# Replacing dictionary-driven namespaces, semaphore, credit and DRAM tensor declarations with explicit attribute assignments

A Trainium2 kernel in raw Bass, reviewed for correctness before it was run.

## The reference

~~~python
import numpy as np
import jax
import jax.numpy as jnp
def _softmax(x, axis=-1):
    return jax.nn.softmax(x, axis=axis)
def _gelu(x):
    return jax.nn.gelu(x, approximate=True)
def _silu(x):
    return jax.nn.silu(x)
def _sigmoid(x):
    return jax.nn.sigmoid(x)
def _layernorm(x, axis=-1, eps=1e-05):
    m = jnp.mean(x, axis=axis, keepdims=True)
    v = jnp.var(x, axis=axis, keepdims=True)
    return (x - m) / jnp.sqrt(v + eps)
def _scatter_add(tgt, idx, src, axis=0):
    return tgt.at[idx].add(src)
def _segment_sum(src, seg, n):
    return jax.ops.segment_sum(src, seg, n)
kernel_name = 'mk_gnn_resnorm_d2_gnn_r32_1728c5'
def setup_inputs(seed: int=0):
    np.random.seed(seed)
    _w = jnp.asarray
    def _rec_inputs():
        import jax
        import jax.numpy as jnp
        _gk = jax.random.key(seed)
        x = -0.000202 + 1 * jax.random.normal(jax.random.fold_in(_gk, 1), (3125, 64), jnp.float32)
        _s = jax.random.randint(jax.random.fold_in(_gk, 2), (50000,), 0, 3125, jnp.int32)
        _d = jax.random.randint(jax.random.fold_in(_gk, 3), (50000,), 0, 3125, jnp.int32)
        _loop = jnp.arange(3125, dtype=jnp.int32)
        src = jnp.concatenate([_s, _d, _loop])
        dst = jnp.concatenate([_d, _s, _loop])
        _o = jnp.argsort(dst, stable=True)
        src = src[_o]
        dst = dst[_o]
        edge_attr_32 = -5.16925e-05 + 1.00005 * jax.random.normal(jax.random.fold_in(_gk, 12), (103125, 32), jnp.float32)
        return (x, src, dst, edge_attr_32)
    x, src, dst, edge_attr_32 = _rec_inputs()
    def _L0_gnn_setup():
        import jax, jax.numpy as jnp
        import numpy as np
        N_NODES = 3125
        N_EDGES = 100000
        EDGE_OUT = 32
        HID = 128
        NODE_OUT = 64
        N_GRAPHS = 16
        key = jax.random.key(seed)
        ks = jax.random.split(key, 9)
        x = jax.random.normal(ks[0], (N_NODES, 64), dtype=jnp.float32)
        edge_index = jax.random.randint(ks[1], (2, N_EDGES), 0, N_NODES, dtype=jnp.int64)
        edge_attr = jax.random.normal(ks[2], (N_EDGES, EDGE_OUT), dtype=jnp.float32)
        u = jax.random.normal(ks[3], (N_GRAPHS, 1), dtype=jnp.float32)
        batch = jnp.sort(jax.random.randint(ks[4], (N_NODES,), 0, N_GRAPHS, dtype=jnp.int64))
        d_in = 3 * EDGE_OUT + 1
        W1 = jax.random.normal(ks[5], (d_in, HID), dtype=jnp.float32) / np.sqrt(d_in)
        b1 = jnp.zeros((HID,), dtype=jnp.float32)
        W2 = jax.random.normal(ks[6], (HID, NODE_OUT), dtype=jnp.float32) / np.sqrt(HID)
        b2 = jnp.zeros((NODE_OUT,), dtype=jnp.float32)
        return {'x': x, 'edge_index': edge_index, 'edge_attr': edge_attr, 'u': u, 'batch': batch, 'W1': W1, 'b1': b1, 'W2': W2, 'b2': b2}
    _L0_gnn_all = _L0_gnn_setup()
    _L0_gnn_in = {k: v for k, v in _L0_gnn_all.items() if k in ('u', 'W1', 'b1', 'W2', 'b2')}
    del _L0_gnn_all
    def _L1_gnn_setup():
        import jax, jax.numpy as jnp
        import numpy as np
        N_NODES = 50000
        N_EDGES = 50000
        C = 64
        EDGE_H = 64
        RAW_EDGE = 32
        NUM_LAYERS = 3
        NEG_SLOPE = 0.2
        def _gatv2_layer(x, src, dst, e_proj, Wl, bl, Wr, br, att, bias, n_nodes):
            xl = x @ Wl + bl
            xr = x @ Wr + br
            e = xl[src] + xr[dst] + e_proj
            e = jnp.where(e > 0, e, NEG_SLOPE * e)
            s = e @ att
            m = jax.ops.segment_max(s, dst, num_segments=n_nodes)
            m = jnp.where(jnp.isfinite(m), m, 0.0)
            a = jnp.exp(s - m[dst])
            denom = jax.ops.segment_sum(a, dst, num_segments=n_nodes)
            alpha = a / (denom[dst] + 1e-16)
            out = jax.ops.segment_sum(xl[src] * alpha[:, None], dst, num_segments=n_nodes)
            return out + bias
        key = jax.random.key(seed)
        ks = jax.random.split(key, 16)
        inp = {'x': jax.random.normal(ks[0], (N_NODES, C), dtype=jnp.float32), 'edge_index': jax.random.randint(ks[1], (2, N_EDGES), 0, N_NODES, dtype=jnp.int64), 'edge_attr': jax.random.normal(ks[2], (N_EDGES, RAW_EDGE), dtype=jnp.float32), 'W_emb': jax.random.normal(ks[3], (RAW_EDGE, EDGE_H), dtype=jnp.float32) * RAW_EDGE ** (-0.5), 'b_emb': jnp.zeros((EDGE_H,), dtype=jnp.float32), 'Wl': jax.random.normal(ks[4], (NUM_LAYERS, C, C), dtype=jnp.float32) * C ** (-0.5), 'bl': jnp.zeros((NUM_LAYERS, C), dtype=jnp.float32), 'Wr': jax.random.normal(ks[5], (NUM_LAYERS, C, C), dtype=jnp.float32) * C ** (-0.5), 'br': jnp.zeros((NUM_LAYERS, C), dtype=jnp.float32), 'We': jax.random.normal(ks[6], (NUM_LAYERS, EDGE_H, C), dtype=jnp.float32) * EDGE_H ** (-0.5), 'att': jax.random.normal(ks[7], (NUM_LAYERS, C), dtype=jnp.float32) * C ** (-0.5), 'bias': jnp.zeros((NUM_LAYERS, C), dtype=jnp.float32)}
        return inp
    _L1_gnn_all = _L1_gnn_setup()
    _L1_gnn_in = {k: v for k, v in _L1_gnn_all.items() if k in ('W_emb', 'b_emb', 'Wl', 'bl', 'Wr', 'br', 'We', 'att', 'bias')}
    del _L1_gnn_all
    return {'x': x, 'src': src, 'dst': dst, 'edge_attr_32': edge_attr_32, 'L0_gnn_u': _L0_gnn_in['u'], 'L0_gnn_W1': _L0_gnn_in['W1'], 'L0_gnn_b1': _L0_gnn_in['b1'], 'L0_gnn_W2': _L0_gnn_in['W2'], 'L0_gnn_b2': _L0_gnn_in['b2'], 'L1_gnn_W_emb': _L1_gnn_in['W_emb'], 'L1_gnn_b_emb': _L1_gnn_in['b_emb'], 'L1_gnn_Wl': _L1_gnn_in['Wl'], 'L1_gnn_bl': _L1_gnn_in['bl'], 'L1_gnn_Wr': _L1_gnn_in['Wr'], 'L1_gnn_br': _L1_gnn_in['br'], 'L1_gnn_We': _L1_gnn_in['We'], 'L1_gnn_att': _L1_gnn_in['att'], 'L1_gnn_bias': _L1_gnn_in['bias']}
def reference(x, src, dst, edge_attr_32, L0_gnn_u, L0_gnn_W1, L0_gnn_b1, L0_gnn_W2, L0_gnn_b2, L1_gnn_W_emb, L1_gnn_b_emb, L1_gnn_Wl, L1_gnn_bl, L1_gnn_Wr, L1_gnn_br, L1_gnn_We, L1_gnn_att, L1_gnn_bias):
    import jax
    import jax.numpy as jnp
    def _L0_gnn_ref(x, edge_index, edge_attr, u, batch, W1, b1, W2, b2):
        import jax, jax.numpy as jnp
        import numpy as np
        N_NODES = 3125
        N_EDGES = 100000
        EDGE_OUT = 32
        HID = 128
        NODE_OUT = 64
        N_GRAPHS = 16
        N = x.shape[0]
        row = edge_index[0]
        seg_sum = jax.ops.segment_sum(edge_attr, row, num_segments=N)
        seg_max = jax.ops.segment_max(edge_attr, row, num_segments=N)
        cnt = jax.ops.segment_sum(jnp.ones((edge_attr.shape[0], 1), edge_attr.dtype), row, num_segments=N)
        seg_mean = seg_sum / jnp.maximum(cnt, 1.0)
        seg_max = jnp.where(cnt > 0, seg_max, 0.0)
        h = jnp.concatenate([seg_sum, seg_max, seg_mean, u[batch]], axis=1)
        h = jax.nn.relu(h @ W1 + b1)
        return h @ W2 + b2
    def _L1_gnn_ref(x, edge_index, edge_attr, W_emb, b_emb, Wl, bl, Wr, br, We, att, bias):
        import jax, jax.numpy as jnp
        import numpy as np
        N_NODES = 50000
        N_EDGES = 50000
        C = 64
        EDGE_H = 64
        RAW_EDGE = 32
        NUM_LAYERS = 3
        NEG_SLOPE = 0.2
        def _gatv2_layer(x, src, dst, e_proj, Wl, bl, Wr, br, att, bias, n_nodes):
            xl = x @ Wl + bl
            xr = x @ Wr + br
            e = xl[src] + xr[dst] + e_proj
            e = jnp.where(e > 0, e, NEG_SLOPE * e)
            s = e @ att
            m = jax.ops.segment_max(s, dst, num_segments=n_nodes)
            m = jnp.where(jnp.isfinite(m), m, 0.0)
            a = jnp.exp(s - m[dst])
            denom = jax.ops.segment_sum(a, dst, num_segments=n_nodes)
            alpha = a / (denom[dst] + 1e-16)
            out = jax.ops.segment_sum(xl[src] * alpha[:, None], dst, num_segments=n_nodes)
            return out + bias
        n = x.shape[0]
        edge_h = edge_attr @ W_emb + b_emb
        loop = jnp.arange(n, dtype=edge_index.dtype)
        src = jnp.concatenate([edge_index[0], loop])
        dst = jnp.concatenate([edge_index[1], loop])
        mean_eh = jnp.mean(edge_h, axis=0)
        edge_h_full = jnp.concatenate([edge_h, jnp.broadcast_to(mean_eh, (n, EDGE_H))], axis=0)
        h = x
        for l in range(NUM_LAYERS):
            e_proj = edge_h_full @ We[l]
            h = _gatv2_layer(h, src, dst, e_proj, Wl[l], bl[l], Wr[l], br[l], att[l], bias[l], n)
            if l < NUM_LAYERS - 1:
                h = jax.nn.relu(h)
        return h
    edge_index = jnp.stack([src, dst])
    batch0 = jnp.zeros((3125,), jnp.int32)
    x = _layernorm(x + _L0_gnn_ref(x, edge_index, edge_attr_32, L0_gnn_u, batch0, L0_gnn_W1, L0_gnn_b1, L0_gnn_W2, L0_gnn_b2), axis=-1)
    x = _layernorm(x + _L1_gnn_ref(x, edge_index, edge_attr_32, L1_gnn_W_emb, L1_gnn_b_emb, L1_gnn_Wl, L1_gnn_bl, L1_gnn_Wr, L1_gnn_br, L1_gnn_We, L1_gnn_att, L1_gnn_bias), axis=-1)
    return x
_drawn_inputs = setup_inputs
def setup_inputs(seed=0):
    import zlib
    import numpy as np
    out = dict(_drawn_inputs(seed))
    spreads = {'L0_gnn_b1': (0.0, 0.289),
     'L0_gnn_b2': (0.0, 0.1),
     'L1_gnn_b_emb': (0.0, 0.8),
     'L1_gnn_bl': (0.0, 0.1),
     'L1_gnn_br': (0.0, 2.0),
     'L1_gnn_bias': (0.0, 0.1)}
    factors = {'L0_gnn_u': 3.019, 'L1_gnn_W_emb': 8.0, 'L1_gnn_Wr': 8.0, 'L1_gnn_We': 8.0}
    for name, (base, spread) in spreads.items():
        noise = np.random.default_rng([zlib.crc32(name.encode()), seed]).standard_normal(out[name].shape)
        drawn = base * np.exp(spread * noise) if base else spread * noise
        out[name] = jnp.asarray(drawn.astype(out[name].dtype))
    for name, factor in factors.items():
        out[name] = (out[name] * factor).astype(out[name].dtype)
    return out
~~~

## The kernel before

This version passed the check below.

Parts that the change does not touch are left out, as marked.

~~~python
from contextlib import ExitStack
from types import SimpleNamespace
import concourse.bass as bass
import concourse.mybir as mybir
F32, BF16, I32, U32 = mybir.dt.float32, mybir.dt.bfloat16, mybir.dt.int32, mybir.dt.uint32
ALU, ACT, AX = mybir.AluOpType, mybir.ActivationFunctionType, mybir.AxisListType
ENG = mybir.EngineType
P = 128
NODES, EDGES = 3125, 103125
EC, C, HID, LAYERS = 32, 64, 128, 3
G = 24
NG = 34
T = G * NG
ROWS = T * P
NT = 25
NPAD = NT * P
ACCW = NPAD + P
LO = 64
HI = NPAD // LO
HL = HI + LO
RW = EC + 1
QUARTERS = 4
STEPS = T // QUARTERS // 4
QROWS = ROWS // QUARTERS
BAT = 8
SC = C + 2
BIG = 1e30
NEG_SLOPE, EPS, DEN_EPS = 0.2, 1e-5, 1e-16
WIN = "node ids lie in [0, 3125]"
def b3(ap, n):
    return ap[:, :, None].to_broadcast([ap.shape[0], ap.shape[1], n])
def rep(ap, n):
    return ap[:, None, :].to_broadcast([ap.shape[0], n, ap.shape[1]])
def alone(eng, k):
    eng.sem_inc(k.passed, 1)
def chain(eng, sem):
    count = [0]
    def run(ins):
        count[0] += 1
        ins.then_inc(sem, 1)
        eng.wait_ge(sem, count[0])
    return run
def setup(nc, k, d):
    with ExitStack() as c:
        def sb(name, shape, dt=F32):
            return c.enter_context(nc.sbuf_tensor(name, shape, dt))
        def sem(name):
            return c.enter_context(nc.semaphore(name))
        iota_i = sb("iota_i", [P, P], I32)
        hi_i, lo_i = sb("hi_i", [P, T], I32), sb("lo_i", [P, T], I32)
        dst_i = sb("dst_i", [P, T], I32)
        dstg_i = sb("dstg_i", [G, NG * P], I32)
        last_i = sb("last_i", [1, T], I32)
        last_f, single = sb("last_f", [1, T]), sb("single", [1, T])
        dst_f = sb("dst_f", [P, T])
        emb4, embx = sb("emb4", [C, P]), sb("embx", [C, C + 1])
        we = sb("we", [C, LAYERS, C])
        ids_in, weights_in = sem("ids_in"), sem("weights_in")
        pool_step, dve_step, const_ready = sem("setup_pool"), sem("setup_dve"), sem("const_ready")
        dstf_ready, base_ready, emb_ready, wc_ready = sem("dstf_ready"), sem("base_ready"), sem("emb_ready"), sem("wc_ready")
        zero_ready, zero_out = sem("zero_ready"), sem("zero_out")
        base_ps = [c.enter_context(nc.psum_tensor(f"base_ps{h}", [P, 512], F32)) for h in range(2)]
        wc_ps = c.enter_context(nc.psum_tensor("wc_ps", [P, 512], F32))
        wx_ps = c.enter_context(nc.psum_tensor("wx_ps", [P, 512], F32))
        block = c.enter_context(nc.Block())
        @block.sync
        def _(sp):
            sp.dma_start(k.src_i[:], d.src).then_inc(ids_in, 16)
            sp.dma_start(dst_i[:], d.dst).then_inc(ids_in, 16)
            sp.dma_start(dstg_i[:], d.dstg).then_inc(ids_in, 16)
            sp.dma_start(last_i[:], d.dst[P - 1:P, :]).then_inc(ids_in, 16)
            sp.dma_start(k.base_i[:], d.dst[0:1, :]).then_inc(ids_in, 16)
            sp.dma_start(k.x[:], d.x).then_inc(weights_in, 16)
            sp.dma_start(k.w1[0:97, :], d.w1).then_inc(weights_in, 16)
            sp.dma_start(k.w1[97:98, :], d.b1[None, :]).then_inc(weights_in, 16)
            sp.dma_start(k.w2[:], d.w2).then_inc(weights_in, 16)
            sp.dma_start(k.b2[:], d.b2.partition_broadcast(P)).then_inc(weights_in, 16)
            sp.dma_start(k.u[:], d.u[0].partition_broadcast(P)).then_inc(weights_in, 16)
            sp.dma_start(k.att_all[:], d.att.partition_broadcast(P)).then_inc(weights_in, 16)
            sp.dma_start(k.bias_all[:], d.bias.partition_broadcast(P)).then_inc(weights_in, 16)
            sp.dma_start(k.wlr_all[0:C, :, 0:C], d.wl.rearrange("l c n -> c l n")).then_inc(weights_in, 16)
            sp.dma_start(k.wlr_all[0:C, :, C:2 * C], d.wr.rearrange("l c n -> c l n")).then_inc(weights_in, 16)
            sp.dma_start(k.wlr_all[C:C + 1, :, 0:C], d.bl[None]).then_inc(weights_in, 16)
            sp.dma_start(k.wlr_all[C:C + 1, :, C:2 * C], d.br[None]).then_inc(weights_in, 16)
            sp.dma_start(we[:], d.we.rearrange("l c n -> c l n")).then_inc(weights_in, 16)
            sp.wait_ge(zero_ready, 1)
            for q in range(QUARTERS):
                sp.dma_start(emb4[:, EC * q:EC * (q + 1)], d.wembt).then_inc(weights_in, 16)
            sp.dma_start(embx[:, C:C + 1], d.bemb).then_inc(weights_in, 16)
            sp.wait_ge(zero_ready, 2)
            sp.dma_start(d.xr_d[NPAD:NPAD + P, :], k.acc[:, 0:C]).then_inc(zero_out, 16)
            sp.wait_ge(zero_out, 16)
        @block.gpsimd
# ... lines 94 to 172 left out
def histogram(nc, k, d):
    with ExitStack() as c:
        def sb(name, shape, dt=F32):
            return c.enter_context(nc.sbuf_tensor(name, shape, dt))
        def sem(name):
            return c.enter_context(nc.semaphore(name))
# ... lines 179 to 183 left out
        cps = c.enter_context(nc.psum_tensor("counts_ps", [P, 512], F32))
        ops = c.enter_context(nc.psum_tensor("offset_ps", [P, 512], F32))
# ... lines 186 to 232 left out
def sort(nc, k, d):
    with ExitStack() as c:
        def sb(name, shape, dt=F32):
            return c.enter_context(nc.sbuf_tensor(name, shape, dt))
        def ps(name, dt=F32, n=512):
            return c.enter_context(nc.psum_tensor(name, [P, n], dt))
        def sem(name):
            return c.enter_context(nc.semaphore(name))
# ... lines 241 to 363 left out
def scan(nc, k, d):
    R = 3
    W = 4 * P
    with ExitStack() as c:
        def sb(name, shape, dt=F32):
            return c.enter_context(nc.sbuf_tensor(name, shape, dt))
        def ps(name):
            return c.enter_context(nc.psum_tensor(name, [P, W], F32))
        def sem(name):
            return c.enter_context(nc.semaphore(name))
# ... lines 374 to 524 left out
def nodes(nc, k, d):
    NF = 3 * EC + 2
    CH = [range(4 * c, min(4 * c + 4, NT)) for c in range((NT + 3) // 4)]
    with ExitStack() as c:
        def sb(name, shape, dt=F32):
            return c.enter_context(nc.sbuf_tensor(name, shape, dt))
        def ps(name):
            return c.enter_context(nc.psum_tensor(name, [P, 512], F32))
        def sem(name):
            return c.enter_context(nc.semaphore(name))
# ... lines 535 to 649 left out
def project(nc, k, d, s, l):
    with ExitStack() as c:
        pp = [c.enter_context(nc.psum_tensor(f"proj_ps{b}", [P, 512], F32)) for b in range(2)]
        CH = [range(4 * n, min(4 * n + 4, NT)) for n in range((NT + 3) // 4)]
        N = len(CH)
# ... lines 655 to 666 left out
        def _(dve):
# ... lines 668 to 670 left out
            for n, tiles in enumerate(CH):
                if n % 2 == 0:
                    w = len(tiles)
                    dve.wait_ge(s.projected, N * l + n + 1)
                    dve.tensor_copy(k.xlr[:, tiles[0]:tiles[0] + w, :],
                                    pp[0][:, 0:w * P].rearrange("p (i n) -> p i n", n=2 * C)).then_inc(s.rows_ready_v, 1)
        @block.tensor
        def _(pe):
            pe.wait_ge(s.weights_ready, l + 1)
            for n, tiles in enumerate(CH):
                if n >= 2:
                    if n % 2:
                        pe.wait_ge(s.rows_ready_a, (N // 2) * l + n // 2)
                    else:
                        pe.wait_ge(s.rows_ready_v, (N - N // 2) * l + n // 2)
                for j, i in enumerate(tiles):
                    mm = pe.matmul(pp[n % 2][:, j * P:(j + 1) * P], k.hT[0:C + 1, i * P:(i + 1) * P], k.wlr[:],
                                   start=True, stop=True, skip_group_check=True)
                mm.then_inc(s.projected, 1)
        @block.sync
        def _(sp):
            for n, tiles in enumerate(CH):
                if n % 2:
                    sp.wait_ge(s.rows_ready_a, (N // 2) * l + n // 2 + 1)
                else:
                    sp.wait_ge(s.rows_ready_v, (N - N // 2) * l + n // 2 + 1)
                t = slice(tiles[0], tiles[-1] + 1)
                for part, to in ((slice(0, C), d.xl_d), (slice(C, 2 * C), d.xr_d[0:NPAD, :])):
                    sp.dma_start(to.rearrange("(i p) n -> p i n", p=P)[:, t, :], k.xlr[:, t, part]).then_inc(s.rows_out, 16)
            sp.wait_ge(s.rows_out, 32 * N * (l + 1))
            alone(sp, k)
def finish(nc, k, d, s, l):
    CH = [range(4 * n, min(4 * n + 4, NT)) for n in range((NT + 3) // 4)]
    N = len(CH)
    with ExitStack() as c:
        def sb(name, shape, dt=F32):
            return c.enter_context(nc.sbuf_tensor(name, shape, dt))
        fp = [c.enter_context(nc.psum_tensor(f"fin_ps{b}", [P, 512], F32)) for b in range(2)]
        tp = [c.enter_context(nc.psum_tensor(f"hT_ps{b}", [P, 512], F32)) for b in range(2)]
# ... lines 710 to 713 left out
        STEPS_F = 15
        @block.tensor
        def _(pe):
            for n, tiles in enumerate(CH):
                if n >= 2:
                    pe.wait_ge(s.sums_copied, N * l + n - 1)
                for j, i in enumerate(tiles):
                    mm = pe.transpose(fp[n % 2][:, j * SC:(j + 1) * SC], k.acc[0:SC, i * P:(i + 1) * P], k.ident[0:SC, 0:SC])
                mm.then_inc(s.sums_turned, 1)
            pe.wait_ge(s.h_ready, l + 1)
            alone(pe, k)
            for n, tiles in enumerate(CH):
                if n >= 2:
                    pe.wait_ge(s.h_copied, N * l + n - 1)
                    alone(pe, k)
                for j, i in enumerate(tiles):
                    mm = pe.transpose(tp[n % 2][0:C, j * P:(j + 1) * P], k.h[:, i, :], k.ident[:])
                mm.then_inc(s.h_turned, 1)
        @block.scalar
        def _(act):
            act.wait_ge(s.pair_ready, l + 1)
            act.activation(w2[:], w2[:], ACT.Exp).then_inc(s.pair_exp, 1)
            for n, tiles in enumerate(CH):
                w = len(tiles) * P
                act.wait_ge(s.h_turned, N * l + n + 1)
                act.activation(k.hT[0:C, tiles[0] * P:tiles[0] * P + w], tp[n % 2][0:C, 0:w], ACT.Copy).then_inc(s.h_copied, 1)
        @block.vector
        def _(dve):
            done = [0]
            def step(ins):
                done[0] += 1
                ins.then_inc(s.finish_step, 1)
                dve.wait_ge(s.finish_step, STEPS_F * l + done[0])
            xl, xr = k.xlr[:, :, 0:C], k.xlr[:, :, C:2 * C]
            step(dve.tensor_tensor(el[:], xl, xr, ALU.add))
# ... lines 749 to 752 left out
            for n, tiles in enumerate(CH):
                w = len(tiles)
                dve.wait_ge(s.sums_turned, N * l + n + 1)
                dve.tensor_copy(sums[:, tiles[0]:tiles[0] + w, :],
                                fp[n % 2][:, 0:w * SC].rearrange("p (i n) -> p i n", n=SC)).then_inc(s.sums_copied, 1)
            dve.wait_ge(s.sums_copied, N * (l + 1))
            shift = sums[:, :, SC - 1]
            step(dve.tensor_tensor(top[:], shift, loop_s[:], ALU.max))
            dve.tensor_tensor(w2[:, 0, :], shift, top[:], ALU.subtract)
            dve.tensor_tensor(w2[:, 1, :], loop_s[:], top[:], ALU.subtract).then_inc(s.pair_ready, 1)
            dve.wait_ge(s.pair_exp, l + 1)
            step(dve.tensor_tensor(den[:], sums[:, :, C], w2[:, 0, :], ALU.mult))
            step(dve.scalar_tensor_tensor(den[:], den[:], DEN_EPS, w2[:, 1, :], ALU.add, ALU.add))
            step(dve.reciprocal(den[:], den[:]))
            step(dve.tensor_tensor(w2[:], w2[:], den[:, None, :].to_broadcast([P, 2, NT]), ALU.mult))
            step(dve.tensor_tensor(k.h[:], sums[:, :, 0:C], b3(w2[:, 0, :], C), ALU.mult))
            step(dve.tensor_tensor(el[:], xl, b3(w2[:, 1, :], C), ALU.mult))
            step(dve.tensor_tensor(k.h[:], k.h[:], el[:], ALU.add))
            step(dve.tensor_tensor(k.h[:], k.h[:], rep(k.bias[:], NT), ALU.add))
            step(dve.tensor_scalar(k.h[:], k.h[:], k.low[:, 0:1], None, ALU.max))
            assert done[0] == STEPS_F
            dve.sem_inc(s.h_ready, 1)
def output(nc, k, d):
    with ExitStack() as c:
        mean, var = (c.enter_context(nc.sbuf_tensor(n, [P, NT], F32)) for n in ("mean_o", "var_o"))
        dve_step, var_ready, std_ready, z_ready, out_done = (
            c.enter_context(nc.semaphore(n)) for n in ("out_dve", "var_o_ready", "std_o_ready", "z_ready", "out_done"))
        block = c.enter_context(nc.Block())
        full = NODES // P
        @block.vector
        def _(dve):
            step = chain(dve, dve_step)
            step(dve.tensor_tensor(k.x[:], k.x[:], k.h[:], ALU.add))
            norm(dve, step, k, k.x, k.h, mean, var, var_ready, std_ready, 1).then_inc(z_ready, 1)
        @block.scalar
        def _(act):
            act.wait_ge(var_ready, 1)
            act.activation(var[:], var[:], ACT.Sqrt).then_inc(std_ready, 1)
        @block.sync
        def _(sp):
            sp.wait_ge(z_ready, 1)
            sp.dma_start(d.out[0:full * P, :].rearrange("(i p) n -> p i n", p=P), k.h[:, 0:full, :]).then_inc(out_done, 16)
            sp.dma_start(d.out[full * P:NODES, :], k.h[0:NODES - full * P, full, :]).then_inc(out_done, 16)
            sp.wait_ge(out_done, 32)
CREDITS = dict(m_evacuated=2, e_used=2, e_ready=9, weighted=3, agg_evacuated=8, joined_all=1, window_done=1)
def edges(nc, k, d, s, l):
    R = 3
    SLOT = [(NG - r + R - 1) // R for r in range(R)]
    HALF = G // 2
    with ExitStack() as c:
        def sb(name, shape, dt=F32):
            return c.enter_context(nc.sbuf_tensor(name, shape, dt))
        def ps(name):
            return c.enter_context(nc.psum_tensor(name, [P, 512], F32))
        m = [sb(f"m{r}", [P, G, P]) for r in range(R)]
        mt = sb("mt", [P, G, P])
        xg = [sb(f"xg{r}", [P, G, C]) for r in range(R)]
        idx = [sb(f"idx{r}", [P, G], I32) for r in range(R)]
        xw = [sb(f"xw{r}", [P, G, C]) for r in range(R)]
        at = [sb(f"at{r}", [P, G // 4 * P]) for r in range(R)]
        e = sb("e", [P, G, C])
        score = [sb(f"score{r}", [P, G]) for r in range(R)]
        bar, last, first, run = sb("bar_e", [G, P]), sb("last", [G, P]), sb("first", [G, P]), sb("run_e", [G, P])
        ends, shift = sb("ends", [G, P]), sb("shift", [G, P])
        dif, wt, shift_out = sb("dif", [G, P + 1]), sb("wt", [G, P + 1]), sb("shift_out", [G, P])
        crow, cin_row, cin = sb("crow", [1, G + 1]), sb("cin_row", [1, G]), sb("cin", [G, 1])
        scale_d = sb("scale_d", [G, G])
        sw = sb("sw", [P, G, SC])
        rescale = sb("rescale", [SC, G])
        head = sb("head", [SC, G])
        m_ps = [ps(f"m_ps{b}") for b in range(2)]
        e_ps = [ps(f"e_ps{b}") for b in range(2)]
        agg_ps = [ps(f"agg_ps{b}") for b in range(2)]
        s_ps, w_ps = ps("s_ps"), ps("w_ps")
        st = s_ps[0:G, 0:P]
        cin_ps = s_ps[0:G, P:P + 1]
        top_row = w_ps[0:1, 0:G]
        wt_ps, sh_ps, res_ps = w_ps[:, 32:32 + G], w_ps[:, 64:64 + G], s_ps[0:SC, 256:256 + G]
        xr_windows = d.xr_d
        block = c.enter_context(nc.Block())
        def skewed(eng, a, b):
            if a:
                a(0, 0)
            with eng.Fori(0, (NG - 1) // R) as i:
# ... lines 837 to 848 left out
        def _(sp):
            def a(i, r):
                g = i * R + r
                for h in range(2):
# ... lines 853 to 855 left out
                    if h == 0:
                        sp.wait_ge(s.e_ready, N(i, r) * 3 + 3)
                        sp.dma_start(at[r][:], d.attrt[:, bass.ds(g * (G // 4 * P), G // 4 * P)]).then_inc(s.at_in[r], 16)
                    for j in range(HALF):
                        sp.dma_start(xw[r][:, h * HALF + j, :], xr_windows[bass.ds(base[j], P), :]).then_inc(s.xw_in[r], 16)
            skewed(sp, a, None)
        @block.gpsimd
        def _(pool):
            def a(i, r):
                g = i * R + r
                pool.wait_ge(s.weighted, N(i, r) + 1)
                alone(pool, k)
                pool.tensor_copy(idx[r][:], k.src_i[:, bass.ds(g * G, G)]).then_inc(s.idx_ready, 1)
                pool.wait_ge(s.idx_ready, N(i, r) + 1)
                alone(pool, k)
                for j in range(G):
# ... lines 872 to 876 left out
        def _(dve):
            def a(i, r):
                g, n = i * R + r, N(i, r)
                dve.wait_ge(s.agg_evacuated, n * 6 + 2)
                dve.tensor_tensor(m[r][:], rep(k.iota[:], G), b3(k.loc[:, bass.ds(g * G, G)], P), ALU.is_equal)\
                    .then_inc(s.m_ready, 1)
                dve.wait_ge(s.gathered[r], (nth(i, r) + 1) * (16 * G))
                for q in range(3):
                    dve.wait_ge(s.e_ready, n * 3 + q + 1 + 9)
                    dve.tensor_tensor(e[:, q * BAT:(q + 1) * BAT, :], e_ps[q % 2][:].rearrange("p (j n) -> p j n", n=C),
                                      xg[r][:, q * BAT:(q + 1) * BAT, :], ALU.add).then_inc(s.e_used, 1)
                dve.wait_ge(s.e_used, n * 3 + 3 + 2)
                dve.scalar_tensor_tensor(e[:], e[:], NEG_SLOPE, e[:], ALU.mult, ALU.max).then_inc(s.e_step, 1)
                dve.wait_ge(s.e_step, n * 2 + 1)
                dve.tensor_tensor(e[:], e[:], rep(k.att[:], G), ALU.mult).then_inc(s.e_step, 1)
                dve.wait_ge(s.e_step, n * 2 + 2)
                dve.tensor_reduce(score[r][:], e[:], AX.X, ALU.add).then_inc(s.score_ready, 1)
            def b(i, r):
                g, n = i * R + r, N(i, r)
                done = [0]
                ids = k.dstg[:, bass.ds(g * P, P)]
                def step(ins):
                    done[0] += 1
                    ins.then_inc(s.b_step, 1)
                    dve.wait_ge(s.b_step, n * 12 + done[0])
                step(dve.tensor_tensor(k.eq[:, 1:P], k.dstg[:, bass.ds(g * P + 1, P - 1)], k.dstg[:, bass.ds(g * P, P - 1)], ALU.is_equal))
                dve.tensor_scalar(bar[:], k.eq[:, 0:P], -1.0, BIG, ALU.add, ALU.mult)
                dve.tensor_scalar(last[:], k.eq[:, 1:P + 1], -1.0, 1.0, ALU.mult, ALU.add)
                step(dve.tensor_scalar(first[:], ids, k.dstg[:, bass.ds(g * P, 1)], -1.0, ALU.is_equal, ALU.add))
                dve.wait_ge(s.scores_turned, n + 1)
                dve.tensor_tensor_scan(run[:], bar[:], st, -BIG, ALU.add, ALU.max).then_inc(s.run_ready, 1)
                step(dve.tensor_copy(crow[:, 0:1], k.carry[:]))
                dve.wait_ge(s.top_turned, n + 1)
                step(dve.tensor_tensor_scan(crow[:, 1:G + 1], k.carry_b[:, bass.ds(g * G, G)], top_row, k.carry[:, 0:1],
                                            ALU.add, ALU.max))
                dve.tensor_tensor(cin_row[:], crow[:, 0:G], k.cont_b[:, bass.ds(g * G, G)], ALU.add).then_inc(s.cin_row_ready, 1)
                dve.tensor_copy(k.carry[:], crow[:, G:G + 1])
                step(dve.tensor_tensor(ends[:], run[:], last[:], ALU.mult))
                step(dve.tensor_tensor_scan(shift[:, ::-1], k.eq[:, 1:P + 1][:, ::-1], ends[:, ::-1], 0.0, ALU.mult, ALU.add))
                dve.wait_ge(s.cin_turned, n + 1)
                step(dve.tensor_copy(cin[:], cin_ps))
                step(dve.tensor_scalar(first[:], first[:], BIG, cin[:, 0:1], ALU.mult, ALU.add))
# ... lines 919 to 922 left out
                dve.sem_inc(s.dif_ready, 1)
                dve.wait_ge(s.weights_done, n + 1)
                step(dve.tensor_scalar(scale_d[:], k.ident[0:G, 0:G], wt[:, P:P + 1], None, ALU.mult))
                dve.sem_inc(s.scale_ready, 1)
                dve.wait_ge(s.weights_turned, n + 1)
                dve.wait_ge(s.agg_evacuated, n * 6 + 8)
                step(dve.tensor_copy(sw[:, :, C:SC], w_ps[:, 32:96].rearrange("p (a j) -> p j a", a=2)[:, 0:G, :]))
                assert done[0] == 12
                dve.tensor_tensor(sw[:, :, 0:C], xg[r][:], b3(sw[:, :, C], C), ALU.mult).then_inc(s.weighted, 1)
                base = []
                for h in range(2):
# ... lines 934 to 936 left out
                for j in range(G):
                    if j % 4 == 0:
                        dve.wait_ge(s.agg_evacuated, n * 6 + j // 4 + 1 + 8)
                    col = k.acc[0:SC, bass.ds(base[j], 1)]
                    dve.scalar_tensor_tensor(col, col, rescale[:, j:j + 1], head[:, j:j + 1], ALU.mult, ALU.add)\
                        .then_inc(s.joined, 1)
                    dve.wait_ge(s.joined, n * G + j + 1)
                dve.sem_inc(s.joined_all, 1)
            skewed(dve, a, b)
        @block.scalar
        def _(act):
            def a(i, r):
                n = N(i, r)
                for b in range(G // 4):
                    if b % 2 == 0:
                        act.wait_ge(s.e_ready, n * 3 + b // 2 + 7)
                    act.wait_ge(s.m_turned, n * 6 + b + 1)
                    act.activation(mt[:, 4 * b:4 * b + 4, :], m_ps[b % 2][:].rearrange("p (j n) -> p j n", n=P), ACT.Copy)\
                        .then_inc(s.m_evacuated, 1)
            def b(i, r):
                g, n = i * R + r, N(i, r)
                act.wait_ge(s.dif_ready, n + 1)
                act.activation(wt[:], dif[:], ACT.Exp).then_inc(s.weights_done, 1)
                act.wait_ge(s.scale_turned, n + 1)
                act.wait_ge(s.joined_all, n + 1)
                act.activation(rescale[:], res_ps, ACT.Copy)
                for h in range(2):
# ... lines 964 to 966 left out
                    for q in range(3):
                        b4 = 3 * h + q
                        act.wait_ge(s.agg_ready, n * 6 + b4 + 1)
                        out = agg_ps[b4 % 2]
                        act.activation(head[:, 4 * b4:4 * b4 + 4], out[0:SC, 0:512:P], ACT.Copy)
                        for j in range(4):
                            act.wait_ge(s.window_done, n * G + 4 * b4 + j + 1)
                            alone(act, k)
                            act.activation(k.acc[0:SC, bass.ds(base[4 * q + j] + 1, P - 1)],
                                           out[0:SC, j * P + 1:(j + 1) * P], ACT.Copy).then_inc(s.window_done, 1)
                        act.wait_ge(s.window_done, n * G + 4 * b4 + 5)
                        act.sem_inc(s.agg_evacuated, 1)
            skewed(act, a, b)
        @block.tensor
        def _(pe):
            def turn(r, n, b):
                pe.wait_ge(s.m_evacuated, n * 6 + b + 1)
                for j in range(4):
                    mm = pe.transpose(m_ps[b % 2][:, j * P:(j + 1) * P], m[r][:, 4 * b + j, :], k.ident[:])
                mm.then_inc(s.m_turned, 1)
            def add_up(i, r, q):
                n = N(i, r)
                if q == 0:
                    pe.wait_ge(s.at_in[r], (nth(i, r) + 1) * 16)
                    pe.wait_ge(s.xw_in[r], (nth(i, r) + 1) * (16 * G))
                pe.wait_ge(s.e_used, n * 3 + (2, 1, 3)[q])
                pe.wait_ge(s.m_evacuated, n * 6 + 2 * q + 4)
                out = e_ps[q % 2]
                for h in range(2):
# ... lines 996 to 998 left out
                for j in range(BAT):
                    mm = pe.matmul(out[:, j * C:(j + 1) * C], mt[:, q * BAT + j, :], xw[r][:, q * BAT + j, :],
                                   start=False, stop=(j == BAT - 1), skip_group_check=True)
                mm.then_inc(s.e_ready, 1)
            def a(i, r):
                n = N(i, r)
                pe.wait_ge(s.m_ready, n + 1)
                for b in range(4):
                    turn(r, n, b)
                add_up(i, r, 0)
                turn(r, n, 4)
                turn(r, n, 5)
                add_up(i, r, 1)
                add_up(i, r, 2)
            def b(i, r):
                n = N(i, r)
                pe.wait_ge(s.score_ready, n + 1)
                pe.transpose(st, score[r][:], k.ident[:]).then_inc(s.scores_turned, 1)
                pe.wait_ge(s.run_ready, n + 1)
                alone(pe, k)
                pe.transpose(top_row, run[:, P - 1:P], k.ident[0:G, 0:G]).then_inc(s.top_turned, 1)
                pe.wait_ge(s.cin_row_ready, n + 1)
                alone(pe, k)
                pe.matmul(cin_ps, cin_row[:], k.one[0:1, 0:1], start=True, stop=True, skip_group_check=True)\
                    .then_inc(s.cin_turned, 1)
                pe.wait_ge(s.weights_done, n + 1)
                alone(pe, k)
                pe.transpose(wt_ps, wt[:, 0:P], k.ident[0:G, 0:G])
                pe.transpose(sh_ps, shift_out[:], k.ident[0:G, 0:G]).then_inc(s.weights_turned, 1)
                pe.wait_ge(s.scale_ready, n + 1)
                pe.matmul(res_ps, k.sum_rows[:], scale_d[:], start=True, stop=True, skip_group_check=True)\
                    .then_inc(s.scale_turned, 1)
                pe.wait_ge(s.weighted, n + 1 + 3)
                for b4 in range(G // 4):
                    pe.wait_ge(s.agg_evacuated, n * 6 + b4 - 1 + 8)
                    for j in range(4):
                        t = 4 * b4 + j
                        mm = pe.matmul(agg_ps[b4 % 2][0:SC, j * P:(j + 1) * P], sw[:, t, :], m[r][:, t, :],
                                       start=True, stop=True, skip_group_check=True)
                    mm.then_inc(s.agg_ready, 1)
            skewed(pe, a, b)
def build(nc, d):
    with ExitStack() as c:
        k, s = SimpleNamespace(), SimpleNamespace()
        def sb(name, shape, dt=F32):
            return c.enter_context(nc.sbuf_tensor(name, shape, dt))
        def sem(name):
            return c.enter_context(nc.semaphore(name))
        k.src_i, k.base_i = sb("src_i", [P, T], I32), sb("base_i", [1, T], I32)
        k.x, k.h, k.xlr = sb("x", [P, NT, C]), sb("h", [P, NT, C]), sb("xlr", [P, NT, 2 * C])
        k.hT, k.acc = sb("hT", [C + 1, NPAD]), sb("acc", [P, ACCW])
        k.ident, k.iota, k.ones = sb("ident", [P, P]), sb("iota", [P, P]), sb("ones", [P, P])
        k.iota_b = sb("iota_b", [P, LO], BF16)
        k.loc, k.dstg = sb("loc", [P, T]), sb("dstg", [G, NG * P])
        k.cont_b, k.carry_b = sb("cont_b", [1, T]), sb("carry_b", [1, T])
        k.carry, k.one, k.eq = sb("carry", [1, 1]), sb("one", [1, 1]), sb("eq", [G, P + 1])
        k.sum_rows, k.floor = sb("sum_rows", [G, SC]), sb("floor", [P, LAYERS])
        k.wlr_all, k.bd_all = sb("wlr_all", [C + 1, LAYERS, 2 * C]), sb("bd_all", [P, LAYERS, QUARTERS * C])
        k.att_all, k.bias_all, k.loop_all = (sb(n, [P, LAYERS, C]) for n in ("att_all", "bias_all", "loop_all"))
        k.wlr, k.bd = sb("wlr", [C + 1, 2 * C]), sb("bd", [P, QUARTERS * C])
        k.att, k.bias, k.loop, k.low = sb("att", [P, C]), sb("bias", [P, C]), sb("loop", [P, C]), sb("low", [P, 1])
        k.start_n, k.count_n = sb("start_n", [P, NT]), sb("count_n", [P, NT])
        k.wc = sb("wc", [EC, LAYERS * C])
        k.passed = sem("passed")
        with ExitStack() as early:
            def sb1(name, shape, dt=F32):
                return early.enter_context(nc.sbuf_tensor(name, shape, dt))
            k.w1, k.w2, k.b2, k.u = sb1("w1", [3 * EC + 2, HID]), sb1("w2", [HID, C]), sb1("b2", [P, C]), sb1("u", [P, 1])
            k.sq, k.spread = sb1("sq", [P, NT, C]), sb1("spread", [QUARTERS, P])
            with ExitStack() as sorting:
                def sb2(name, shape, dt=F32):
                    return sorting.enter_context(nc.sbuf_tensor(name, shape, dt))
                k.hi, k.lo = sb2("hi", [P, T]), sb2("lo", [P, T])
                k.earlier, k.upper = sb2("earlier", [P, P]), sb2("upper", [HI, HI])
                k.count_ring = [sb2(f"count_ring{u}", [HI, G, LO]) for u in range(2)]
                setup(nc, k, d)
                histogram(nc, k, d)
                sort(nc, k, d)
            scan(nc, k, d)
            nodes(nc, k, d)
        for name in ("weights_ready projected rows_ready_a rows_ready_v rows_out sums_turned sums_copied h_ready "
                     "h_turned h_copied pair_ready pair_exp finish_step m_ready m_turned m_evacuated "
                     "e_ready e_used e_step score_ready scores_turned run_ready top_turned cin_row_ready cin_turned "
                     "dif_ready weights_done weights_turned scale_ready scale_turned weighted b_step "
                     "agg_ready agg_evacuated window_done joined joined_all idx_ready").split():
            s.__dict__[name] = sem(name)
        s.at_in, s.xw_in, s.gathered = ([sem(f"{n}{r}") for r in range(3)] for n in ("at_in", "xw_in", "gathered"))
        with nc.Block() as block:
            @block.sync
            def _(sp):
                for name, credit in CREDITS.items():
                    sp.sem_inc(s.__dict__[name], credit)
        with nc.Fori(0, LAYERS) as l:
            project(nc, k, d, s, l)
            edges(nc, k, d, s, l)
            finish(nc, k, d, s, l)
        k.sq = c.enter_context(nc.sbuf_tensor("sq_o", [P, NT, C], F32))
        output(nc, k, d)
def kernel(**inputs):
    import numpy as np
    import concourse.bacc as bacc
    from concourse.bass_utils import run_bass_kernel_spmd
    nc = bacc.Bacc("TRN2", target_bir_lowering=False, num_devices=1)
    a = {n: np.asarray(v) for n, v in inputs.items()}
    pad = ROWS - EDGES
    def tiles(v):
        return np.ascontiguousarray(np.pad(v, (0, pad), constant_values=NODES).reshape(T, P).T)
    attr = np.pad(a["edge_attr_32"], ((0, pad), (0, 0))).reshape(T, P, EC)
    dst = np.pad(a["dst"], (0, pad), constant_values=NODES)
    arrays = dict(
        src=tiles(a["src"]), dst=tiles(a["dst"]),
        dstg=dst.reshape(NG, G, P).transpose(1, 0, 2).reshape(G, NG * P),
        attr=attr.transpose(1, 0, 2),
        attrt=attr.reshape(T // 4, 4, P, EC).transpose(1, 3, 0, 2).reshape(P, T // 4 * P),
        x=np.pad(a["x"], ((0, NPAD - NODES), (0, 0))).reshape(NT, P, C).transpose(1, 0, 2),
        w1=a["L0_gnn_W1"], b1=a["L0_gnn_b1"], w2=a["L0_gnn_W2"], b2=a["L0_gnn_b2"], u=a["L0_gnn_u"],
        wembt=a["L1_gnn_W_emb"].T, bemb=a["L1_gnn_b_emb"].reshape(C, 1), wl=a["L1_gnn_Wl"], bl=a["L1_gnn_bl"],
        wr=a["L1_gnn_Wr"], br=a["L1_gnn_br"], we=a["L1_gnn_We"], att=a["L1_gnn_att"], bias=a["L1_gnn_bias"])
    arrays = {n: np.ascontiguousarray(v) for n, v in arrays.items()}
    d = SimpleNamespace(**{n: nc.dram_tensor(f"in_{n}", v.shape, mybir.dt.from_np(v.dtype), kind="ExternalInput").ap()
                           for n, v in arrays.items()})
    d.out = nc.dram_tensor("out", (NODES, C), F32, kind="ExternalOutput").ap()
    for name, shape in dict(tables=(2, NPAD), sorted=(ROWS, RW), runs=(ROWS, 2 * EC), xl_d=(NPAD, C),
                            xr_d=(NPAD + P, C)).items():
        d.__dict__[name] = nc.dram_tensor(name, shape, F32).ap()
    build(nc, d)
    r = run_bass_kernel_spmd(nc, [{f"in_{n}": v for n, v in arrays.items()}], core_ids=[0])
    return r.results[0]["out"]
~~~

## The change

The change is meant to be a host-side tidy-up of how the kernel names its resources. `SimpleNamespace`, the `CREDITS` table and the loops that wrote into `__dict__` give way to an empty class `Named` and one explicit assignment per semaphore, input and scratch tensor. The order of creation, names, shapes and initial credits should stay the same, so the emitted program should be the one that already ran.

~~~diff
--- before.py
+++ after.py
@@ -1,6 +1,5 @@
 from contextlib import ExitStack
-from types import SimpleNamespace
 import concourse.bass as bass
 import concourse.mybir as mybir
 F32, BF16, I32, U32 = mybir.dt.float32, mybir.dt.bfloat16, mybir.dt.int32, mybir.dt.uint32
 ALU, ACT, AX = mybir.AluOpType, mybir.ActivationFunctionType, mybir.AxisListType
@@ -26,8 +25,10 @@
 SC = C + 2
 BIG = 1e30
 NEG_SLOPE, EPS, DEN_EPS = 0.2, 1e-5, 1e-16
 WIN = "node ids lie in [0, 3125]"
+class Named:
+    pass
 def b3(ap, n):
     return ap[:, :, None].to_broadcast([ap.shape[0], ap.shape[1], n])
 def rep(ap, n):
     return ap[:, None, :].to_broadcast([ap.shape[0], n, ap.shape[1]])
@@ -793,9 +794,8 @@
             sp.wait_ge(z_ready, 1)
             sp.dma_start(d.out[0:full * P, :].rearrange("(i p) n -> p i n", p=P), k.h[:, 0:full, :]).then_inc(out_done, 16)
             sp.dma_start(d.out[full * P:NODES, :], k.h[0:NODES - full * P, full, :]).then_inc(out_done, 16)
             sp.wait_ge(out_done, 32)
-CREDITS = dict(m_evacuated=2, e_used=2, e_ready=9, weighted=3, agg_evacuated=8, joined_all=1, window_done=1)
 def edges(nc, k, d, s, l):
     R = 3
     SLOT = [(NG - r + R - 1) // R for r in range(R)]
     HALF = G // 2
@@ -1038,9 +1038,9 @@
                     mm.then_inc(s.agg_ready, 1)
             skewed(pe, a, b)
 def build(nc, d):
     with ExitStack() as c:
-        k, s = SimpleNamespace(), SimpleNamespace()
+        k, s = Named(), Named()
         def sb(name, shape, dt=F32):
             return c.enter_context(nc.sbuf_tensor(name, shape, dt))
         def sem(name):
             return c.enter_context(nc.semaphore(name))
@@ -1075,20 +1075,29 @@
                 histogram(nc, k, d)
                 sort(nc, k, d)
             scan(nc, k, d)
             nodes(nc, k, d)
-        for name in ("weights_ready projected rows_ready_a rows_ready_v rows_out sums_turned sums_copied h_ready "
-                     "h_turned h_copied pair_ready pair_exp finish_step m_ready m_turned m_evacuated "
-                     "e_ready e_used e_step score_ready scores_turned run_ready top_turned cin_row_ready cin_turned "
-                     "dif_ready weights_done weights_turned scale_ready scale_turned weighted b_step "
-                     "agg_ready agg_evacuated window_done joined joined_all idx_ready").split():
-            s.__dict__[name] = sem(name)
+        s.weights_ready, s.projected, s.rows_ready_a, s.rows_ready_v = sem("weights_ready"), sem("projected"), sem("rows_ready_a"), sem("rows_ready_v")
+        s.rows_out, s.sums_turned, s.sums_copied, s.h_ready = sem("rows_out"), sem("sums_turned"), sem("sums_copied"), sem("h_ready")
+        s.h_turned, s.h_copied, s.pair_ready, s.pair_exp = sem("h_turned"), sem("h_copied"), sem("pair_ready"), sem("pair_exp")
+        s.finish_step, s.m_ready, s.m_turned, s.m_evacuated = sem("finish_step"), sem("m_ready"), sem("m_turned"), sem("m_evacuated")
+        s.e_ready, s.e_used, s.e_step, s.score_ready = sem("e_ready"), sem("e_used"), sem("e_step"), sem("score_ready")
+        s.scores_turned, s.run_ready, s.top_turned, s.cin_row_ready = sem("scores_turned"), sem("run_ready"), sem("top_turned"), sem("cin_row_ready")
+        s.cin_turned, s.dif_ready, s.weights_done, s.weights_turned = sem("cin_turned"), sem("dif_ready"), sem("weights_done"), sem("weights_turned")
+        s.scale_ready, s.scale_turned, s.weighted, s.b_step = sem("scale_ready"), sem("scale_turned"), sem("weighted"), sem("b_step")
+        s.agg_ready, s.agg_evacuated, s.window_done, s.joined = sem("agg_ready"), sem("agg_evacuated"), sem("window_done"), sem("joined")
+        s.joined_all, s.idx_ready = sem("joined_all"), sem("idx_ready")
         s.at_in, s.xw_in, s.gathered = ([sem(f"{n}{r}") for r in range(3)] for n in ("at_in", "xw_in", "gathered"))
         with nc.Block() as block:
             @block.sync
             def _(sp):
-                for name, credit in CREDITS.items():
-                    sp.sem_inc(s.__dict__[name], credit)
+                sp.sem_inc(s.m_evacuated, 2)
+                sp.sem_inc(s.e_used, 2)
+                sp.sem_inc(s.e_ready, 9)
+                sp.sem_inc(s.weighted, 3)
+                sp.sem_inc(s.agg_evacuated, 8)
+                sp.sem_inc(s.joined_all, 1)
+                sp.sem_inc(s.window_done, 1)
         with nc.Fori(0, LAYERS) as l:
             project(nc, k, d, s, l)
             edges(nc, k, d, s, l)
             finish(nc, k, d, s, l)
@@ -1114,13 +1123,21 @@
         w1=a["L0_gnn_W1"], b1=a["L0_gnn_b1"], w2=a["L0_gnn_W2"], b2=a["L0_gnn_b2"], u=a["L0_gnn_u"],
         wembt=a["L1_gnn_W_emb"].T, bemb=a["L1_gnn_b_emb"].reshape(C, 1), wl=a["L1_gnn_Wl"], bl=a["L1_gnn_bl"],
         wr=a["L1_gnn_Wr"], br=a["L1_gnn_br"], we=a["L1_gnn_We"], att=a["L1_gnn_att"], bias=a["L1_gnn_bias"])
     arrays = {n: np.ascontiguousarray(v) for n, v in arrays.items()}
-    d = SimpleNamespace(**{n: nc.dram_tensor(f"in_{n}", v.shape, mybir.dt.from_np(v.dtype), kind="ExternalInput").ap()
-                           for n, v in arrays.items()})
+    def given(name):
+        v = arrays[name]
+        return nc.dram_tensor(f"in_{name}", v.shape, mybir.dt.from_np(v.dtype), kind="ExternalInput").ap()
+    d = Named()
+    d.src, d.dst, d.dstg, d.attr = given("src"), given("dst"), given("dstg"), given("attr")
+    d.attrt, d.x, d.w1, d.b1 = given("attrt"), given("x"), given("w1"), given("b1")
+    d.w2, d.b2, d.u, d.wembt = given("w2"), given("b2"), given("u"), given("wembt")
+    d.bemb, d.wl, d.bl, d.wr = given("bemb"), given("wl"), given("bl"), given("wr")
+    d.br, d.we, d.att, d.bias = given("br"), given("we"), given("att"), given("bias")
     d.out = nc.dram_tensor("out", (NODES, C), F32, kind="ExternalOutput").ap()
-    for name, shape in dict(tables=(2, NPAD), sorted=(ROWS, RW), runs=(ROWS, 2 * EC), xl_d=(NPAD, C),
-                            xr_d=(NPAD + P, C)).items():
-        d.__dict__[name] = nc.dram_tensor(name, shape, F32).ap()
+    d.tables = nc.dram_tensor("tables", (2, NPAD), F32).ap()
+    d.sorted = nc.dram_tensor("sorted", (ROWS, RW), F32).ap()
+    d.runs = nc.dram_tensor("runs", (ROWS, 2 * EC), F32).ap()
+    d.xl_d, d.xr_d = nc.dram_tensor("xl_d", (NPAD, C), F32).ap(), nc.dram_tensor("xr_d", (NPAD + P, C), F32).ap()
     build(nc, d)
     r = run_bass_kernel_spmd(nc, [{f"in_{n}": v for n, v in arrays.items()}], core_ids=[0])
     return r.results[0]["out"]
~~~

## The check

The check is the build for the chip, then a run in the instruction-level simulator with its race detector on. The run must end, and the outputs must be finite and agree with the reference within bounds. The ways it can end:

A. it passes
B. a data race: two accesses to the same memory (SBUF, PSUM or DRAM) that nothing orders, a PSUM bank conflict among them
C. a semaphore race: a wait that different increments can meet, or an increment or clear that is not ordered with a wait and can change what the wait sees
D. deadlock or hang: instructions wait on each other for ever, whether the build finds the cycle, the simulator stops, or the run times out
E. NaN or inf turns up in an output or on the way
F. wrong values: finite, but they differ from the reference by more than the check allows
G. a read of memory that was never written or still holds another tile's data, or an access out of bounds
H. the build refuses the kernel: no space, an operand or instruction that the hardware rules do not allow, or a check of the builder such as low-precision accumulation
I. the chip stops the program with an error

## The review, before the run

The diff touches no engine instruction inside `setup` through `output`. The risk is a lost or misspelt name, an altered shape, an altered credit, or a removed global that is still used.

**Semaphores.** The old string holds 38 names, from `weights_ready` to `idx_ready`. The new code has nine lines of four and one of two, again 38. Going through both lists name by name gives the same order and the same string for each attribute, for example `s.rows_ready_a` with `sem("rows_ready_a")` and `s.window_done` with `sem("window_done")`. No two attributes share a semaphore and none is swapped. The twelve-name region most easily confused (`scores_turned`, `score_ready`, `scale_ready`, `scale_turned`, `cin_row_ready`, `cin_turned`, `weights_ready`, `weights_done`, `weights_turned`, `top_turned`, `run_ready`, `dif_ready`) is intact. `at_in`, `xw_in` and `gathered` keep their own unchanged line.

**Credits.** A wrong credit would give a deadlock or a race, so each new `sem_inc` is held against the waits.
- `m_evacuated` 2: `turn` waits `n * 6 + b + 1`. Turns 0 and 1 pass at once, and turn 2 needs one evacuation of `m_ps[0]`. ACT adds six a trip.
- `e_used` 2: `add_up` waits `n * 3 + (2, 1, 3)[q]`. At `n = 0`, `q = 0` passes and `q = 2` needs 3, which is one use of `e_ps[0]`.
- `e_ready` 9: SP waits `N * 3 + 3`, which is 3, 6, 9 for the first three trips. It is 12 at trip 3, so trip 0's three groups are done before `at[0]` and `xw[0]` are loaded again. ACT's `+ 7` and DVE's `+ 1 + 9` fit the same 9.
- `weighted` 3: the Pool wait `N(i, r) + 1` passes for three trips. At trip 3 it needs 4, so `xg[0]` is free. PE's `n + 1 + 3` matches.
- `agg_evacuated` 8: DVE's `n * 6 + 2` needs 2, 8, 14, 20. Trip 3 therefore requires twelve real evacuations, which covers trips 0 and 1 before `m[0]` is rewritten. PE's `n * 6 + b4 - 1 + 8` at `n = 0, b4 = 1` needs 8, and at `b4 = 2` needs 9, which is the first evacuation of bank 0.
- `joined_all` 1 and `window_done` 1: ACT waits `n + 1` and `n * G + 4 * b4 + j + 1`, both met by the credit at the start.

All seven values equal the old table, and they are still issued by SP, in the same order, in their own block ahead of `Fori`.

**Inputs.** `arrays` has 20 keys: src, dst, dstg, attr, attrt, x, w1, b1, w2, b2, u, wembt, bemb, wl, bl, wr, br, we, att, bias. The five `given` lines cover all 20 in that order. `given` uses the same name for the tensor and the lookup, so the `in_` names still match the run's input map. Each attribute pairs with its own string; `wl`/`wr`, `bl`/`br` and `attr`/`attrt` are not crossed. `given` reads `arrays` after the `ascontiguousarray` pass, so shapes and dtypes are unchanged.

**Scratch DRAM.** `tables (2, NPAD)`, `sorted (ROWS, RW)`, `runs (ROWS, 2 * EC)`, `xl_d (NPAD, C)` and `xr_d (NPAD + P, C)` keep their shapes, dtype and order. `xr_d` keeps the extra `P` rows that `setup` writes at `d.xr_d[NPAD:NPAD + P, :]`.

**Python.** `class Named: pass` allows attribute assignment and has a `__dict__`. It is defined at module level before use. `k` and `s` are two separate instances, and `d` is a third.

**SBUF, PSUM and numerics.** No allocation, operand, order or scope moved, so space, bank use, initialisation and rounding are those of the passing version.

The place that deserves the least trust is the omitted code: a leftover `SimpleNamespace` or `CREDITS` there would raise a `NameError`. All visible uses of both were replaced. The waits in `edges` carry their credits as literals, so `N` and `nth` have no need of the table.

Chances: A 0.95, B 0.01, C 0.005, D 0.01, E 0.002, F 0.005, G 0.003, H 0.014, I 0.001.

Forecast: A.

## The result

The version passed the check.

## Which parts matter

Each of these was run through the same check:

- the change without its part at lines 2 to 2 (from `from types import SimpleNamespace`) of the kernel before: passed the check
- the change without its part at lines 1079 to 1084 (from `for name in ("weights_ready projected rows_ready_a rows_ready_v rows_o`) of the kernel before: passed the check

## Why

The change rewrites host Python that names resources. No line that issues an instruction in `setup` through `output` is edited, so the question is whether each name still reaches the same semaphore, credit, input and scratch tensor.

**Semaphores.** The old string holds 8 + 8 + 9 + 7 + 6 = 38 names. The new code has nine lines of four and one of two, also 38, in the same order, each attribute with its own string. One run bears on this directly. With the old loop kept, `s.__dict__[name] = sem(name)` on a `Named` object, the kernel also passed, so both spellings serve. A dropped name would raise an AttributeError while the program is built. Two attributes on one semaphore would let foreign increments meet a wait (neither run).

**Credits.** The seven `sem_inc` calls carry the old values, still on SP, in their own block before `nc.Fori(0, LAYERS)`. Small slips here could be fatal.
- `agg_evacuated` at 7 instead of 8 would block DVE before any evacuation is possible. In code order, DVE waits `s.agg_evacuated, n * 6 + 8`, and only later raises `weighted`. PE waits `s.weighted, n + 1 + 3` before the matmuls that raise `agg_ready`. ACT waits for `agg_ready` before `act.sem_inc(s.agg_evacuated, 1)`. So DVE would wait for ACT, ACT for PE, and PE for DVE (not run).
- `e_ready` at 10 instead of 9 would let DVE pass `n * 3 + q + 1 + 9` at n = 0, q = 0 with no real group finished. It would read `e_ps[0]` with nothing ordering it after PE's matmuls (not run).
- `joined_all` at 0 would stop ACT at `s.joined_all, n + 1` in trip 0. DVE raises that semaphore only after waits on evacuations that ACT has yet to make (not run).

**Inputs.** `arrays` has 20 keys and the five `given` lines name all 20. `given` uses one string for both the lookup and the tensor name, so the `in_` map of the run still fits. The quiet danger is a crossed pair. `wl` and `wr` have one shape, as do `bl` and `br`, and `src` and `dst`. A swap of these keeps every shape, so no shape check would refuse it, and it could give finite wrong values (not run). The pairs read straight, and the passing comparison with the reference agrees.

**Scratch tensors.** All five keep their shapes. `xr_d` keeps `NPAD + P` rows, which is 3328. `setup` writes rows `NPAD:NPAD + P`, so with `NPAD` rows alone that DMA would name rows past the end of the tensor (not run).

**Removed names.** The visible uses of `SimpleNamespace` and `CREDITS` are all replaced. The whole change passed without the import, so no code that the build executes still needs it. Keeping the import also passed, so its removal is neutral.

**What is not settled.** No run isolates the credits, `given`, `Named` or the scratch tensors; they are covered only by passing runs that contain them all together. No dump shows the two emitted programs to be identical. `N`, `nth` and most of `skewed` lie in lines left out, so counts beyond the first trips rest on the earlier version having passed with the same waits.

## On a chip

By the code, the change alters no instruction, so it adds nothing new for a chip run; no chip run is shown for either version. What stays open belongs to the kernel as a whole: the Trainium skill's "PSUM — Partial Sum Buffer" says the hardware does not arbitrate two engines on one bank and quadrant, so the unchanged semaphore guards have to hold under real timing.

## The review in hindsight

The forecast was right. The deciding steps were the one-to-one comparisons: 38 semaphore names in order, "All seven values equal the old table", all 20 inputs each paired with its own string, and the extra `P` rows of `xr_d`. Because the operands and waits are untouched, equality with the passing version carries the answer. Working the credits against the waits then explains why each value matters.

There is one small gap. For `agg_evacuated` the review checked DVE's `n * 6 + 2` and PE's `n * 6 + b4 - 1 + 8`, but not DVE's `n * 6 + 8` ahead of the copy into `sw`. At n = 0 that wait needs the full credit of 8 before any evacuation is possible, so it is one that fixes the value from below. The comparison with the old table covered it. The suspicion about leftover globals in omitted lines was fairly kept open, and the run closed it.

## What to carry to other kernels

When a change replaces loops over names with written-out assignments, compare the two lists item by item: count, order, attribute against string, initial value and shape. Give most care to slips the build may not see, such as two inputs of one shape crossed or a starting credit off by one. For each credit, look for an early wait that cannot be met without all of it, since that wait exposes a value that is too small, and check separately that a larger value would not let some wait pass too soon.
